# A change to a kernel

A Trainium2 kernel in Tile. Each change is traced through the code before it is run; then its result is given, and at the end why.

## The kernel

This version passes the check below.

~~~python
import math
from contextlib import ExitStack
import concourse.bass as bass
import concourse.tile as tile
from concourse import mybir
from concourse.masks import make_identity, make_lower_triangular, make_upper_triangular
from concourse._compat import with_exitstack
FP = mybir.dt.float32
AF = mybir.ActivationFunctionType
ALU = mybir.AluOpType
AX = mybir.AxisListType
P = 128
NH = 16
DH = 16
LN_EPS = 1e-5
DEN_EPS = 1e-6
def keep_written_order(tc):
    before = {}
    order = mybir.DependencyInfo(mybir.DependencyClass.NoSync, mybir.DependencyReason.DATA)
    for ins in list(tc.nc.cur_bb.bb.instructions):
        if ins.engine in before:
            tc.add_manual_dep(ins, before[ins.engine].name, order, reason="written order")
        before[ins.engine] = ins
@with_exitstack
def kernel_body(
    ctx: ExitStack,
    tc: tile.TileContext,
    x: bass.AP,
    w_attn: bass.AP,
    b_attn: bass.AP,
    w_proj: bass.AP,
    b_proj: bass.AP,
    omega: bass.AP,
    wgT: bass.AP,
    bg: bass.AP,
    wiT: bass.AP,
    woT: bass.AP,
    aT: bass.AP,
    bT: bass.AP,
    cT: bass.AP,
    wmod: bass.AP,
    out: bass.AP,
):
    nc = tc.nc
    B, T, C = x.shape
    KC = C // P
    M = omega.shape[1]
    E = wgT.shape[1]
    ER = aT.shape[1]
    R_ = ER // E
    F = wiT.shape[1]
    NF = F // P
    TB = 512
    NT = TB // P
    NBLK = T // TB
    NG = 4
    HG = NH // NG
    HW = 2 * DH
    CH = 8
    CG = P // 4
    W0, RHO = ER, ER + 1
    TH = TB // 2
    RG = 4
    assert M == P and KC == 2 and C == NH * DH and ER + 2 <= HW and RG * HW == P
    const = ctx.enter_context(tc.tile_pool(name="const", bufs=1))
    work = ctx.enter_context(tc.tile_pool(name="work", bufs=2))
    dram = ctx.enter_context(
        tc.tile_pool(name="dram", bufs=2, space=bass.MemoryType.DRAM)
    )
    psum = ctx.enter_context(tc.tile_pool(name="psum", bufs=4, space=bass.MemoryType.PSUM))
    def mm_tile(name):
        return psum.tile([P, TB], FP, tag="mm", name=name)
    def side_tile(name):
        return psum.tile([P, TB], FP, tag="side", name=name, bufs=2)
    N = B * NBLK
    st = {}
    def load(i, pieces=1):
        b, blk = divmod(i, NBLK)
        xt = work.tile([P, NT, C], FP, tag="xt", name=f"xt{i}", bufs=5)
        src = x[b, blk * TB : (blk + 1) * TB, :].rearrange("(t p) c -> p t c", p=P)
        n = NT // pieces
        for t in range(0, NT, n):
            nc.sync.dma_start(xt[:, t : t + n, :], src[:, t : t + n, :])
        st[i] = {"x": xt}
    w_sb = const.tile([P, KC, 3 * C], FP, name="w_sb")
    wi_sb = const.tile([P, KC, F], FP, name="wi_sb")
    wga_sb = const.tile([P, KC, E + ER], FP, name="wga_sb")
    bg_bc = const.tile([P, E], FP, name="bg_bc")
    bqk = const.tile([P, 4], FP, name="bqk")
    bv_bc = const.tile([P, C], FP, name="bv_bc")
    lb_sb = const.tile([P, F], FP, name="lb_sb")
    los = [const.tile([P, NT, RG, HW], FP, name=f"los{n}") for n in range(2)]
    om = const.tile([P, M], FP, name="om")
    wp_g = [const.tile([P, KC, C], FP, name=f"wp_g{b}") for b in range(B)]
    wo_g = [const.tile([P, NF, C], FP, name=f"wo_g{b}") for b in range(B)]
    bp_g = [const.tile([P, C], FP, name=f"bp_g{b}") for b in range(B)]
    modT = const.tile([P, 12, B], FP, name="modT")
    scale1 = const.tile([P, 2, KC, B], FP, name="scale1")
    ct_sb = const.tile([P, KC, B], FP, name="ct_sb")
    nc.sync.dma_start(ct_sb, cT.rearrange("(k p) b -> p k b", p=P))
    load(0, NT)
    wm = []
    for n in range(6):
        wm.append(work.tile([P, KC, C], FP, tag="g", name=f"wm{n}", bufs=NF))
    wmv = wmod.rearrange("(k p) n -> p k n", p=P)
    wav = w_attn.rearrange("(k p) n -> p k n", p=P)
    for n in (0, 1):
        nc.scalar.dma_start(wm[n], wmv[:, :, n * C : (n + 1) * C])
    cs = const.tile([P, KC, B], FP, name="cs")
    sig = const.tile([P, KC, B], FP, name="sig")
    nc.scalar.activation(sig, ct_sb, AF.Exp, scale=-1.0)
    nc.scalar.dma_start(bqk, b_attn[0 : 2 * C].rearrange("(c p) -> p c", p=P))
    for n in (1, 0):
        nc.scalar.dma_start(w_sb[:, :, n * C : (n + 1) * C], wav[:, :, n * C : (n + 1) * C])
    nc.vector.memset(om, -0.5)
    nc.vector.tensor_scalar_add(sig, sig, 1.0)
    nc.vector.reciprocal(sig, sig)
    nc.vector.tensor_mul(cs, ct_sb, sig)
    for j in range(HG):
        nc.sync.dma_start(om[2 * DH * j : 2 * DH * j + DH, :], omega)
    nc.sync.dma_start(w_sb[:, :, 2 * C : 3 * C], wav[:, :, 2 * C : 3 * C])
    nc.sync.dma_start(bv_bc, b_attn[2 * C : 3 * C].partition_broadcast(P))
    load(1)
    ident = const.tile([P, P], FP, name="ident")
    make_identity(nc, ident)
    lnm = const.tile([P, 1], FP, name="lnm")
    nc.vector.memset(lnm, -0.5 * math.log(M))
    mhalf = const.tile([P, NT], FP, name="mhalf")
    nc.vector.memset(mhalf, -0.5)
    def twice(ap):
        return ap.rearrange("p (j d) -> p j d", d=DH).unsqueeze(2).to_broadcast([P, HG, 2, DH])
    def halves(ap):
        return ap.rearrange("p (j s d) -> p j s d", s=2, d=DH)
    dup = work.tile([P, 2, P], FP, tag="rho", name="dup", bufs=1)
    for g in range(2):
        nc.gpsimd.tensor_copy(halves(dup[:, g, :]), twice(ident[:, g * P // 2 : (g + 1) * P // 2]))
    second_row = work.tile([P, P], FP, tag="kt", name="second_row")
    nc.vector.memset(halves(second_row[:])[:, :, 0, :], 0.0)
    nc.vector.memset(halves(second_row[:])[:, :, 1, :], 1.0)
    on_second = const.tile([P, 2], FP, name="on_second")
    nc.vector.tensor_mul(second_row, second_row, ident)
    nc.vector.tensor_reduce(on_second[:, 0:1], second_row, AX.X, ALU.add)
    nc.vector.tensor_scalar(on_second[:, 1:2], on_second[:, 0:1], -1.0, 1.0, ALU.mult, ALU.add)
    causal = [const.tile([P, P], FP, name=f"causal{n}") for n in range(2)]
    make_upper_triangular(nc, causal[0], val=1.0, diag=True)
    make_lower_triangular(nc, causal[1], val=1.0, diag=True)
    pa = [psum.tile([P, TB], FP, tag=f"pa{n}", name=f"pa{n}", bufs=1) for n in range(2)]
    spread = const.tile([2 * HW, P], FP, name="spread")
    tie = const.tile([P, E, E], FP, name="tie")
    csb = []
    def constants():
        for n in range(2):
            nc.vector.memset(pa[n], 0.0)
            nc.gpsimd.memset(los[n], 0.0)
        for b in range(B):
            csb.append(work.tile([P, KC, P], FP, tag="r", name=f"csb{b}"))
            nc.vector.tensor_copy(csb[b], cs[:, :, b : b + 1].to_broadcast([P, KC, P]))
        for n, w in ((0, W0), (1, RHO)):
            r0 = n * HW
            nc.vector.tensor_copy(
                spread[r0 : r0 + HW, :],
                ident[r0 : r0 + HW, r0 + w : r0 + w + 1].to_broadcast([HW, P]),
            )
        nc.vector.memset(tie, 0.0)
        for e in range(1, E):
            nc.vector.memset(tie[:, e, 0:e], 1.0)
    def load_more(s):
        if s == 0:
            for n in (3, 4, 2, 5):
                nc.sync.dma_start(wm[n], wmv[:, :, n * C : (n + 1) * C])
        elif s == 1:
            for b in range(B):
                nc.sync.dma_start(wp_g[b], w_proj.rearrange("(k p) n -> p k n", p=P))
                nc.sync.dma_start(bp_g[b], b_proj.partition_broadcast(P))
        elif s == 4:
            nc.sync.dma_start(wga_sb[:, :, 0:E], wgT.rearrange("(k p) n -> p k n", p=P))
            nc.sync.dma_start(wga_sb[:, :, E : E + ER], aT.rearrange("(k p) n -> p k n", p=P))
            nc.sync.dma_start(bg_bc, bg.partition_broadcast(P))
        elif s == 5:
            nc.sync.dma_start(wo_g[0], woT.rearrange("(k p) n -> p k n", p=P))
        elif s == 6:
            for j in range(RG):
                nc.sync.dma_start(lb_sb[HW * j : HW * j + ER, :], bT)
        elif s == 8:
            nc.sync.dma_start(wi_sb, wiT.rearrange("(k p) n -> p k n", p=P))
        elif s == 9:
            nc.sync.dma_start(wo_g[1], woT.rearrange("(k p) n -> p k n", p=P))
    def columns(which):
        pm = mm_tile(f"pm{which}")
        pmv = pm[:, 0 : 4 * B].rearrange("p (n b) -> p n b", b=B)
        for n in range(4):
            for k in range(KC):
                nc.tensor.matmul(
                    pmv[:, n, :],
                    wm[3 * which + n // 2][:, k, (n % 2) * P : (n % 2 + 1) * P],
                    cs[:, k, :],
                    start=(k == 0),
                    stop=(k == KC - 1),
                )
        nc.vector.tensor_copy(modT[:, 6 * which : 6 * which + 4, :], pmv)
        nc.vector.tensor_scalar_add(
            scale1[:, which], modT[:, 6 * which + 2 : 6 * which + 4, :], 1.0
        )
    def gate(b, gi):
        pg = mm_tile(f"pg{b}_{gi}")
        for k in range(KC):
            nc.tensor.matmul(
                pg[:, 0:C], csb[b][:, k, :], wm[2 + 3 * gi][:, k, :],
                start=(k == 0), stop=(k == KC - 1),
            )
        gt2 = work.tile([P, 2, C], FP, tag="rho", name=f"gate{b}_{gi}", bufs=1)
        sgn, row = gt2[:, 0, :], gt2[:, 1, :]
        nc.vector.tensor_scalar(sgn, pg[:, 0:C], 0.0, 2.0, ALU.is_ge, ALU.mult)
        nc.vector.tensor_scalar_add(sgn, sgn, -1.0)
        nc.vector.tensor_mul(row, pg[:, 0:C], sgn)
        nc.vector.scalar_tensor_tensor(row, row, 0.25, sgn, ALU.max, ALU.mult)
        if gi == 0:
            nc.vector.tensor_mul(
                wp_g[b], wp_g[b], row.unsqueeze(1).to_broadcast([P, KC, C])
            )
            nc.vector.tensor_mul(bp_g[b], bp_g[b], row)
        else:
            rows_g[b] = row
    rows_g = {}
    def gate_wo(b, f0, f1):
        for f in range(f0, f1, 2):
            nc.vector.tensor_mul(
                wo_g[b][:, f : f + 2, :], wo_g[b][:, f : f + 2, :],
                rows_g[b].unsqueeze(1).to_broadcast([P, 2, C]),
            )
    def ln_stats(src, nm):
        stats = work.tile([P, NT, 6], FP, tag="stats", name=f"stats{nm}")
        mv = work.tile([P, NT, 2], FP, tag="mv", name=f"mv{nm}")
        for t in range(NT):
            nc.vector.bn_stats(stats[:, t, :], src[:, t, :])
            nc.vector.bn_aggr(mv[:, t, :], stats[:, t, :])
        rstd = work.tile([P, NT], FP, tag="rstd", name=f"rstd{nm}")
        nc.vector.tensor_scalar_add(rstd, mv[:, :, 1], LN_EPS)
        nc.gpsimd.tensor_tensor(rstd, rstd, mhalf, ALU.pow)
        return mv, rstd
    def ln_apply(src, mv, rstd, nm):
        xh = work.tile([P, NT, C], FP, tag="xh", name=f"xh{nm}", bufs=1)
        for t in range(NT):
            nc.vector.tensor_scalar(
                xh[:, t, :], src[:, t, :], mv[:, t, 0:1], rstd[:, t : t + 1],
                ALU.subtract, ALU.mult,
            )
        return xh
    def to_channels(src, dst, b, which, nm):
        for k in range(KC):
            pt = (mm_tile if which else side_tile)(f"pt{nm}_{k}")
            for t in range(NT):
                nc.tensor.transpose(
                    pt[:, t * P : (t + 1) * P], src[:, t, k * P : (k + 1) * P], ident
                )
            parts = ((0, 1), (1, -1)) if which == 0 else ((None, 1),)
            for odd, step in parts:
                out, ins = (
                    ap if odd is None else
                    ap.rearrange("p (a o u) -> p a o u", o=2, u=P)[:, :, odd, :]
                    for ap in (dst[:, k, :], pt[:])
                )
                nc.vector.tensor_scalar(
                    out if step > 0 else out[:, :, ::-1], ins,
                    scale1[:, which, k, b : b + 1],
                    modT[:, 6 * which + k, b : b + 1],
                    ALU.mult, ALU.add,
                )
    def norm1_stats(i):
        st[i]["ln"] = ln_stats(st[i]["x"], f"a{i}")
    def norm1(i):
        s = st[i]
        s["xh"] = ln_apply(s["x"], *s["ln"], f"a{i}")
    def add_bias(i):
        s = st[i]
        nc.gpsimd.tensor_add(
            s["x"], s["x"], bp_g[i // NBLK][:].unsqueeze(1).to_broadcast([P, NT, C])
        )
    def channels1(i):
        s = st[i]
        s["hT"] = work.tile([P, KC, TB], FP, tag="hT", name=f"hT{i}", bufs=1)
        to_channels(s["xh"], s["hT"], i // NBLK, 0, f"a{i}")
        s["feat"], s["qd"] = {}, {}
    def query_key(i, n):
        s = st[i]
        pq = side_tile(f"pq{i}_{n}")
        for k in range(KC):
            nc.tensor.matmul(
                pq, w_sb[:, k, n * P : (n + 1) * P], s["hT"][:, k, :],
                start=(k == 0), stop=(k == KC - 1),
            )
        qs = work.tile([P, 2, TB], FP, tag="qs", name=f"qs{i}_{n}")
        nc.vector.tensor_scalar(
            qs[:, 0, :], pq, bqk[:, n : n + 1], 1.0 / math.sqrt(DH), ALU.add, ALU.mult
        )
        nc.scalar.activation(qs[:, 1, :], qs[:, 0, :], AF.Square)
        qd = dram.tile([2 * HG, 2, DH, TB], FP, tag="qd", name=f"qd{i}_{n}", bufs=4)
        nc.sync.dma_start(qd[:, 0], qs[:, 0, :])
        if i == 0:
            nc.scalar.dma_start(qd[:, 1], qs[:, 1, :])
        else:
            nc.sync.dma_start(qd[:, 1], qs[:, 1, :])
        s["qd"][n] = qd
    def bias_twice():
        pb = mm_tile("pb")
        for g in range(2):
            nc.tensor.matmul(pb[:, 4 * g : 4 * g + 4], dup[:, g, :], bqk, start=True, stop=True)
        st["bias"] = const.tile([P, 2, 4], FP, name="bias_twice")
        nc.vector.tensor_copy(st["bias"], pb[:, 0:8].rearrange("p (g n) -> p g n", n=4))
    def weights_twice(g, side, tag):
        wd = work.tile([P, KC, P], FP, tag=tag, name=f"wd{g}{side}", bufs=2 if tag == "y" else 1)
        c0 = side * C + g * P // 2
        for k in range(KC):
            nc.gpsimd.tensor_copy(halves(wd[:, k, :]), twice(w_sb[:, k, c0 : c0 + P // 2]))
        st["wd", g, side] = wd
    def features_at_once(g, side, tag):
        s = st[0]
        pq = mm_tile(f"pd{g}{side}")
        for k in range(KC):
            nc.tensor.matmul(
                pq, st["wd", g, side][:, k, :], s["hT"][:, k, :],
                start=(k == 0), stop=(k == KC - 1),
            )
        z = work.tile(
            [P, 2, TB], FP, tag=tag, name=f"z{g}{side}", bufs=2 if tag == "qs" else 1
        )
        nc.vector.tensor_scalar(
            z[:, 0, :], pq, st["bias"][:, g, 2 * side : 2 * side + 1], 1.0 / math.sqrt(DH),
            ALU.add, ALU.mult,
        )
        nc.scalar.activation(
            z[:, 1, :], z[:, 0, :], AF.Identity, scale=on_second[:, 0:1], bias=on_second[:, 1:2]
        )
        f = work.tile([P, TB], FP, tag=f"f{side}{g}", name=f"f0_{side}{g}", bufs=1)
        nc.vector.tensor_mul(f, z[:, 0, :], z[:, 1, :])
        s["feat"][side, g] = f
    def reload(i, n, hf):
        side, g = divmod(2 * n + hf, NG)
        f = work.tile([P, TB], FP, tag=f"f{side}{g}", name=f"f{i}_{side}{g}", bufs=1)
        nc.sync.dma_start(f, st[i]["qd"][n][hf * HG : (hf + 1) * HG].rearrange("j s d t -> (j s d) t"))
        st[i]["feat"][side, g] = f
    def values(i, t):
        s = st[i]
        if t == 0:
            s["v"] = work.tile([P, NT, NH, HW], FP, tag="v", name=f"v{i}")
            nc.gpsimd.memset(s["v"][:, :, :, DH:HW], 1.0)
        pv = side_tile(f"pv{i}_{t}")
        for k in range(KC):
            nc.tensor.matmul(
                pv[:, 0:C], s["hT"][:, k, t * P : (t + 1) * P], w_sb[:, k, 2 * C : 3 * C],
                start=(k == 0), stop=(k == KC - 1),
            )
        nc.vector.tensor_add(
            s["v"][:, t, :, 0:DH],
            pv[:, 0:C].rearrange("p (h d) -> p h d", d=DH),
            bv_bc[:].rearrange("p (h d) -> p h d", d=DH),
        )
    S, phi, turned, staged, y = {}, {}, {}, {}, {}
    def features(i, g, side):
        f = st[i]["feat"][side, g]
        pps = []
        for j in range(HG):
            pp = mm_tile(f"pp{i}_{g}{j}{side}")
            rs = slice(2 * DH * j, 2 * DH * (j + 1))
            nc.tensor.matmul(
                pp, om[rs, :], f[rs, :], start=True, stop=True, tile_position=(2 * DH * j, 0)
            )
            pps.append(pp)
        return i, g, side, pps
    def exponentials(i, g, side, pps):
        for j in range(HG):
            ph = work.tile(
                [P, TB], FP, tag=f"phi{side}", name=f"phi{i}_{g}{j}{side}", bufs=2 * HG
            )
            nc.scalar.activation(ph, pps[j], AF.Exp, bias=lnm)
            phi[i, g, side, j] = ph
    def carried(i, t):
        return (i % NBLK, t) != (NBLK - 1, NT - 1)
    def keys(i, g, t, tile):
        if not carried(i, t):
            return
        pk = tile(f"pk{i}_{g}{t}")
        for j in range(HG):
            nc.tensor.transpose(
                pk[:, j * P : (j + 1) * P], phi[i, g, 1, j][:, t * P : (t + 1) * P], ident
            )
        turned[i, g, t] = pk
    def keep_keys(i, g, t):
        if (i, g, t) in turned:
            kt = work.tile([P, HG, M], FP, tag="kt", name=f"kt{i}_{g}{t}")
            nc.scalar.copy(kt[:].rearrange("p h m -> p (h m)"), turned[i, g, t])
            turned[i, g, t] = kt
    def scores(*chunks):
        for j in range(HG):
            for i, g, t in sorted(chunks, key=lambda chunk: chunk[2] % 2):
                t0 = t * P
                for c in range(3, -1, -1) if t % 2 else range(4):
                    q0, q1 = (0, (c + 1) * CG) if t % 2 else (c * CG, P)
                    nc.tensor.matmul(
                        pa[t % 2][c * CG : (c + 1) * CG, j * P + q0 : j * P + q1],
                        phi[i, g, 1, j][:, t0 + c * CG : t0 + (c + 1) * CG],
                        phi[i, g, 0, j][:, t0 + q0 : t0 + q1],
                        start=True, stop=True,
                    )
    def mask(i, g, t):
        am = work.tile([P, HG, P], FP, tag="am", name=f"am{i}_{g}{t}")
        nc.vector.tensor_mul(
            am, pa[t % 2][:].rearrange("p (h q) -> p h q", h=HG),
            causal[t % 2][:].unsqueeze(1).to_broadcast([P, HG, P]),
        )
        staged[i, g, t] = am
    def outputs(i, g, ts):
        sums, ys = (side_tile(f"{nm}{i}_{g}{ts[0]}") for nm in ("ps", "py"))
        rows = [slice(j * HW, (j + 1) * HW) for j in range(HG)]
        v = st[i]["v"]
        before, added = [], []
        for t in ts:
            ps, kt = sums[:, (t % 2) * P : (t % 2 + 1) * P], turned.pop((i, g, t), None)
            before.append(None if i % NBLK == 0 and t == 0 else S[g])
            if kt is None:
                continue
            for j in range(HG):
                for c in range(4):
                    cg = slice(c * CG, (c + 1) * CG)
                    nc.tensor.matmul(
                        ps[cg, rows[j]], kt[:, j, cg], v[:, t, g * HG + j, :],
                        start=True, stop=True,
                    )
            S[g] = work.tile([P, P], FP, tag=f"S{g}", name=f"S{i}_{g}{t}", bufs=3)
            added.append((S[g], ps, before[-1]))
        for new, ps, old in added:
            if old is None:
                nc.vector.tensor_copy(new, ps)
            else:
                nc.vector.tensor_add(new, ps, old)
        if ts[0] == 0:
            y[g] = work.tile([P, TB], FP, tag="y", name=f"y{i}_{g}")
        for t, state in zip(ts, before):
            tok = slice(t * P, (t + 1) * P)
            py, am = ys[:, (t % 2) * P : (t % 2 + 1) * P], staged.pop((i, g, t))
            for j in range(HG):
                nc.tensor.matmul(
                    py[rows[j], :], v[:, t, g * HG + j, :], am[:, j, :],
                    start=True, stop=state is None,
                )
            if state is not None:
                for j in range(HG):
                    nc.tensor.matmul(
                        py[rows[j], :], state[:, rows[j]], phi[i, g, 0, j][:, tok],
                        start=False, stop=True,
                    )
        for t in ts:
            tok, py = slice(t * P, (t + 1) * P), ys[:, (t % 2) * P : (t % 2 + 1) * P]
            nc.scalar.copy(y[g][:, tok][:, ::-1] if t % 2 else y[g][:, tok], py)
        if ts[-1] == NT - 1:
            if g == 0:
                st[i]["ydr"] = dram.tile([NG, HG, 2, DH, TB], FP, tag="ydr", name=f"ydr{i}")
            nc.sync.dma_start(st[i]["ydr"][g].rearrange("j s d t -> (j s d) t"), y[g])
    def divide_load(i):
        s = st[i]
        den = work.tile([P, TB // CH], FP, tag="den", name=f"den{i}")
        nc.sync.dma_start(
            den, s["ydr"][:, :, 1, 0, :].rearrange("g j (c t) -> (g j) c t", c=CH)
        )
        num = work.tile([P, KC, TB], FP, tag="num", name=f"num{i}", bufs=1)
        for k in range(KC):
            nc.sync.dma_start(
                num[:, k, :],
                s["ydr"][2 * k : 2 * k + 2, :, 0].rearrange("g j d t -> (g j) d t"),
            )
        s["den"], s["yT"] = den, num
    def divide_invert(i):
        s = st[i]
        den = s["den"]
        nc.vector.tensor_scalar_add(den, den, DEN_EPS)
        nc.vector.reciprocal(den, den)
        rdr = dram.tile([NH, TB], FP, tag="rdr", name=f"rdr{i}")
        nc.sync.dma_start(rdr[:].rearrange("h (c t) -> (h c) t", c=CH), den)
        inv = work.tile([P, KC, TB], FP, tag="xh", name=f"inv{i}", bufs=1)
        for k in range(KC):
            nc.sync.dma_start(
                inv[:, k, :],
                rdr[k * 8 : (k + 1) * 8, :].unsqueeze(1).to_broadcast([8, DH, TB]),
            )
        s["inv"] = inv
    def divide(i):
        s = st[i]
        for k in range(KC):
            nc.vector.tensor_mul(s["yT"][:, k, :], s["yT"][:, k, :], s["inv"][:, k, :])
    def project(i, t0, t1):
        s = st[i]
        for t in range(t0, t1):
            po = side_tile(f"po{i}_{t}")
            for k in range(KC):
                nc.tensor.matmul(
                    po[:, 0:C], s["yT"][:, k, t * P : (t + 1) * P], wp_g[i // NBLK][:, k, :],
                    start=(k == 0), stop=(k == KC - 1),
                )
            nc.vector.tensor_add(s["x"][:, t, :], po[:, 0:C], s["x"][:, t, :])
    def norm2_stats(i):
        st[i]["ln"] = ln_stats(st[i]["x"], f"f{i}")
    def norm2(i):
        st[i]["xh"] = ln_apply(st[i]["x"], *st[i]["ln"], f"f{i}")
    def channels2(i):
        h2 = work.tile([P, KC, TB], FP, tag="h2", name=f"h2_{i}", bufs=1)
        to_channels(st[i]["xh"], h2, i // NBLK, 1, f"f{i}")
        st[i]["h2"] = h2
    def router(i):
        s = st[i]
        pr = side_tile(f"pr{i}")
        prv = pr[:, 0 : NT * (E + ER)].rearrange("p (t n) -> p t n", n=E + ER)
        for t in range(NT):
            for k in range(KC):
                for c in range(4):
                    t0 = t * P + c * CG
                    nc.tensor.matmul(
                        prv[c * CG : (c + 1) * CG, t, :],
                        s["h2"][:, k, t0 : t0 + CG], wga_sb[:, k, :],
                        start=(k == 0), stop=(k == KC - 1),
                    )
        lo = work.tile([P, NT, E, R_], FP, tag="lo", name=f"lo{i}")
        nc.vector.tensor_copy(
            lo[:].rearrange("p t e r -> p t (e r)"), prv[:, :, E : E + ER]
        )
        sc = work.tile([P, NT, E], FP, tag="sc", name=f"sc{i}")
        nc.vector.tensor_add(
            sc, prv[:, :, 0:E], bg_bc[:].unsqueeze(1).to_broadcast([P, NT, E])
        )
        red = work.tile([P, NT, 1], FP, tag="red", name=f"red{i}")
        nc.vector.tensor_reduce(red, sc, AX.X, ALU.max)
        nc.vector.tensor_tensor(sc, sc, red[:].to_broadcast([P, NT, E]), ALU.subtract)
        nc.scalar.activation(sc, sc, AF.Exp)
        s["lo"], s["sc"] = lo, sc
    def choose(i):
        s = st[i]
        lo, sc = s["lo"], s["sc"]
        tot = work.tile([P, NT, 1], FP, tag="tot", name=f"tot{i}")
        nc.vector.tensor_reduce(tot, sc, AX.X, ALU.add)
        nc.vector.reciprocal(tot, tot)
        nc.vector.tensor_mul(sc, sc, tot[:].to_broadcast([P, NT, E]))
        other = sc[:].unsqueeze(2).to_broadcast([P, NT, E, E])
        own = sc[:].unsqueeze(3).to_broadcast([P, NT, E, E])
        gt = work.tile([P, NT, E, E], FP, tag="gt", name=f"gt{i}")
        eq = work.tile([P, NT, E, E], FP, tag="eq", name=f"eq{i}")
        nc.vector.tensor_tensor(gt, other, own, ALU.is_gt)
        nc.vector.tensor_tensor(eq, other, own, ALU.is_equal)
        nc.vector.tensor_mul(eq, eq, tie[:].unsqueeze(1).to_broadcast([P, NT, E, E]))
        nc.vector.tensor_add(gt, gt, eq)
        rank = work.tile([P, NT, E], FP, tag="rank", name=f"rank{i}")
        nc.vector.tensor_reduce(rank, gt, AX.X, ALU.add)
        sel = work.tile([P, 2, NT, E], FP, tag="sel", name=f"sel{i}")
        for sl in range(2):
            nc.vector.scalar_tensor_tensor(
                sel[:, sl], rank, float(sl), sc, ALU.is_equal, ALU.mult
            )
        wt = work.tile([P, 2, NT, 1], FP, tag="wt", name=f"wt{i}")
        nc.vector.tensor_reduce(wt[:, :, :, 0], sel, AX.X, ALU.add)
        is2 = work.tile([P, NT, E], FP, tag="is2", name=f"is2{i}")
        nc.vector.tensor_scalar(is2, rank, 1.0, None, ALU.is_equal)
        nc.vector.tensor_mul(sel[:, 1], is2, wt[:, 0].to_broadcast([P, NT, E]))
        nc.vector.tensor_tensor(sel[:, 1], sel[:, 1], sel[:, 0], ALU.subtract)
        for n in range(2):
            nc.vector.tensor_mul(
                los[n][:, :, 0, 0:ER].rearrange("p t (e r) -> p t e r", r=R_),
                lo, sel[:, n].unsqueeze(3).to_broadcast([P, NT, E, R_]),
            )
        nc.vector.tensor_copy(los[0][:, :, 0, W0 : W0 + 1], wt[:, 0])
        inv = work.tile([P, NT, 1], FP, tag="iw", name=f"iw{i}")
        nc.vector.reciprocal(inv, wt[:, 0])
        nc.vector.tensor_mul(los[0][:, :, 0, RHO : RHO + 1], wt[:, 1], inv)
        for n in range(2):
            nc.vector.tensor_copy(
                los[n][:, :, 1:RG, 0 : RHO + 1],
                los[n][:, :, 0:1, 0 : RHO + 1].to_broadcast([P, NT, RG - 1, RHO + 1]),
            )
    def low_rank(i):
        s = st[i]
        s["lT"] = []
        for n in range(2):
            pl = mm_tile(f"pl{i}_{n}")
            for t in range(NT):
                nc.tensor.transpose(
                    pl[:, t * P : (t + 1) * P],
                    los[n][:, t].rearrange("p j r -> p (j r)"), ident,
                )
            lT = work.tile([P, TB], FP, tag=f"lT{n}", name=f"lT{i}_{n}", bufs=1)
            nc.scalar.copy(lT, pl)
            s["lT"].append(lT)
    def weigh(i):
        s = st[i]
        pw = []
        for n in range(2):
            pw.append(mm_tile(f"pw{i}_{n}"))
            rs = slice(HW * n, HW * (n + 1))
            nc.tensor.matmul(
                pw[n], spread[rs, :], s["lT"][0][rs, :],
                start=True, stop=True, tile_position=(HW * n, 0),
            )
        for k in range(KC):
            nc.vector.tensor_mul(s["h2"][:, k, :], s["h2"][:, k, :], pw[0])
        rho = work.tile([P, TB], FP, tag="rho", name=f"rho{i}", bufs=1)
        nc.scalar.copy(rho, pw[1])
        s["rho"], s["g"], s["unit"] = rho, {}, {}
    def low_step(s, n, banks, f0, ts):
        for j, ph in enumerate(banks):
            rs = slice(HW * j, HW * j + ER)
            nc.tensor.matmul(
                ph, lb_sb[rs, (f0 + j) * P : (f0 + j + 1) * P], s["lT"][n][rs, ts],
                start=False, stop=True, skip_group_check=True, tile_position=(HW * j, 0),
            )
    def hidden(i, u, banks=None):
        s = st[i]
        f0, t0 = RG * (u % 2), TH * (u // 2)
        ts = slice(t0, t0 + TH)
        banks = [b[:, 0:TH] for b in banks or [mm_tile(f"ph{i}_{u}{j}") for j in range(RG)]]
        for j, ph in enumerate(banks):
            f = f0 + j
            for k in range(KC):
                nc.tensor.matmul(
                    ph, wi_sb[:, k, f * P : (f + 1) * P], s["h2"][:, k, ts],
                    start=(k == 0), stop=False, skip_group_check=True,
                )
        s["unit"][u] = (banks, f0, ts)
    def first(i, u):
        s = st[i]
        banks, f0, ts = s["unit"][u]
        low_step(s, 0, banks, f0, ts)
        r = [
            work.tile([P, 2, TH], FP, tag="r", name=f"r{i}_{u}{n}") for n in range(2)
        ]
        for j, ph in enumerate(banks):
            nc.scalar.activation(r[j // 2][:, j % 2, :], ph, AF.Relu)
        s["unit"][u] = (banks, f0, ts, r)
    def second(i, u):
        s = st[i]
        banks, f0, ts, r = s["unit"].pop(u)
        low_step(s, 1, banks, f0, ts)
        for j, ph in enumerate(banks):
            f = f0 + j
            if f not in s["g"]:
                s["g"][f] = work.tile([P, TB], FP, tag="g", name=f"g{i}_{f}", bufs=NF)
            g = s["g"][f][:, ts]
            nc.vector.scalar_tensor_tensor(g, ph, 0.0, s["rho"][:, ts], ALU.max, ALU.mult)
            nc.gpsimd.tensor_add(g, g, r[j // 2][:, j % 2, :])
    def finish(i, t, tile=side_tile):
        s = st[i]
        po = tile(f"pf{i}_{t}")
        for f in range(NF):
            nc.tensor.matmul(
                po[:, 0:C], s["g"][f][:, t * P : (t + 1) * P], wo_g[i // NBLK][:, f, :],
                start=(f == 0), stop=(f == NF - 1),
            )
        nc.vector.tensor_add(s["x"][:, t, :], po[:, 0:C], s["x"][:, t, :])
    def store(i):
        b, blk = divmod(i, NBLK)
        nc.sync.dma_start(
            out[b, blk * TB : (blk + 1) * TB, :].rearrange("(t p) c -> p t c", p=P),
            st.pop(i)["x"],
        )
    def finish_last(i, t, f0, f1, banks={}):
        b, blk = divmod(i, NBLK)
        s = st[i]
        if f0 == 0:
            banks[t] = mm_tile(f"pf{i}_{t}")
        po = banks[t][:, 0:C]
        for f in range(f0, f1):
            nc.tensor.matmul(
                po, s["g"][f][:, t * P : (t + 1) * P], wo_g[b][:, f, :],
                start=(f == 0), stop=(f == NF - 1), skip_group_check=True,
            )
        if f1 == NF:
            nc.vector.tensor_add(s["x"][:, t, :], po, s["x"][:, t, :])
            r0 = blk * TB + t * P
            nc.sync.dma_start(out[b, r0 : r0 + P, :], s["x"][:, t, :])
    norm1_stats(0)
    columns(0)
    norm1(0)
    for g, side, tag in ((0, 1, "y"), (0, 0, "y"), (1, 1, "lT0"), (1, 0, "lT1")):
        weights_twice(g, side, tag)
    channels1(0)
    bias_twice()
    features_at_once(0, 1, "qs")
    features_at_once(0, 0, "qs")
    features_at_once(1, 1, "num")
    exponentials(*features(0, 0, 1))
    features_at_once(1, 0, "h2")
    constants()
    values(0, 0)
    exponentials(*features(0, 0, 0))
    query_key(0, 3)
    query_key(0, 1)
    for n, hf in ((3, 0), (1, 0), (3, 1), (1, 1)):
        reload(0, n, hf)
    values(0, 1)
    scores((0, 0, 0), (0, 0, 1))
    mask(0, 0, 0)
    mask(0, 0, 1)
    exponentials(*features(0, 1, 1))
    norm1_stats(1)
    norm1(1)
    PAIRS = NG * NT // 2
    def run_full(i, k, turn):
        a, p, q = i + 1, i - 1, i - 2
        late = a == N
        unit = None
        if (q >= 0 and k < 3) or (p >= 0 and k == 7):
            unit = (q, k + 1) if k < 3 else (p, 0)
        n = ({1: 2, 2: 0, 3: 3, 7: 1} if i == 0 else {0: 2, 1: 0, 2: 3, 7: 1}).get(k)
        if i == 0 and k == 0:
            values(0, 2)
            values(0, 3)
        if a < N and k == (i == 0):
            channels1(a)
        if p >= 0 and k == 3:
            project(p, 0, NT)
            norm2_stats(p)
        if q >= 0:
            t = ({4: 2, 5: 3} if late else {4: 0, 5: 1, 6: 2, 7: 3}).get(k)
            if t is not None:
                finish(q, t)
                if t == 3:
                    store(q)
        if p >= 0:
            if k == 4:
                channels2(p)
            elif k == 6:
                low_rank(p)
            elif k == 7:
                weigh(p)
        if unit and k == 0:
            hidden(*unit)
        if a < N and n is not None:
            query_key(a, n)
        if unit and k:
            hidden(*unit)
        if unit:
            first(*unit)
        if late and k in (1, 2):
            finish(q, k - 1)
        if i == 0:
            if k in (4, 5):
                gate(k - 4, 0)
            elif k == 6:
                columns(1)
        t = ({4: 0, 5: 1, 6: 2, 7: 3} if i == 0 else {0: 0, 1: 1, 2: 2, 7: 3}).get(k)
        if a < N and t is not None:
            values(a, t)
        turn(side_tile if unit else mm_tile)
        if unit:
            second(*unit)
    def amid(i, k):
        a, p = i + 1, i - 1
        if 0 <= p < N:
            if k == 0:
                divide_invert(p)
            elif k == 1:
                divide(p)
            elif k == 3:
                norm2(p)
        if a < N:
            for kk, n, hf in (
                (2, 2, 0), (2, 2, 1), (3, 0, 0), (3, 0, 1), (4, 3, 0), (4, 3, 1), (7, 1, 0), (7, 1, 1),
            ):
                if kk == k:
                    reload(a, n, hf)
        if i == 1:
            if 1 <= k <= 6:
                gate_wo((k - 1) // 3, *((0, 4), (4, 6), (6, 8))[(k - 1) % 3])
            if k in (0, 3):
                gate(k // 3, 1)
    def behind(i, k):
        a, p = i + 1, i - 1
        if 0 <= p < N and k == 5:
            choose(p)
        if i + 2 < N:
            if k == 1:
                load(i + 2)
            elif k == 5:
                norm1_stats(i + 2)
            elif k == 6:
                norm1(i + 2)
        if a < N and k == 6:
            if i == 0:
                add_bias(0)
            add_bias(a)
        if i < N and k == PAIRS - 1:
            divide_load(i)
    def chunk_at(n):
        i, n = divmod(n, NG * NT)
        return i, *divmod(n, NT)
    TOTAL = N * NG * NT
    for i in range(N):
        for k in range(PAIRS):
            n = (i * PAIRS + k) * 2
            g, t = k // 2, 2 * (k % 2)
            def turn(tile):
                for one in (t, t + 1):
                    keys(i, g, one, tile)
                for one in (t, t + 1):
                    keep_keys(i, g, one)
            run_full(i, k, turn)
            if k == 5 and i:
                router(i - 1)
            following = [chunk_at(m) for m in (n + 2, n + 3)] if n + 2 < TOTAL else []
            if following:
                scores(*following)
            outputs(i, g, (t, t + 1))
            gi, gg = divmod(n // NT + 1 + k % 2, NG)
            if gi < N:
                exponentials(*features(gi, gg, k % 2))
            for chunk in following:
                mask(*chunk)
            amid(i, k)
            if i == 0:
                load_more(2 * k)
                load_more(2 * k + 1)
            behind(i, k)
    p, q = N - 1, N - 2
    def other_set(name):
        return pa + [side_tile(f"{name}{n}") for n in range(2)]
    hidden(q, 1, other_set("last1"))
    first(q, 1)
    divide_invert(p)
    hidden(q, 2)
    second(q, 1)
    first(q, 2)
    hidden(q, 3, other_set("last3"))
    second(q, 2)
    first(q, 3)
    finish(q, 0, mm_tile)
    second(q, 3)
    divide(p)
    project(p, 0, NT)
    norm2_stats(p)
    norm2(p)
    finish(q, 1)
    channels2(p)
    finish(q, 2)
    router(p)
    choose(p)
    finish(q, 3)
    store(q)
    low_rank(p)
    weigh(p)
    hidden(p, 0)
    first(p, 0)
    hidden(p, 1, other_set("end1"))
    second(p, 0)
    first(p, 1)
    hidden(p, 2)
    second(p, 1)
    first(p, 2)
    hidden(p, 3, other_set("end3"))
    second(p, 2)
    first(p, 3)
    finish_last(p, 0, 0, NF)
    second(p, 3)
    finish_last(p, 1, 0, NF)
    for f0 in (0, RG):
        for t in (2, 3):
            finish_last(p, t, f0, f0 + RG)
    keep_written_order(tc)
def kernel(**inputs):
    import numpy as _np
    import concourse.bacc as _bacc
    import concourse.tile as _tile
    from concourse import mybir as _mybir
    from concourse.bass_utils import run_bass_kernel_spmd as _run
    a = {k: _np.asarray(v) for k, v in inputs.items()}
    lora_a, lora_b = a["L0_ffn_A"], a["L0_ffn_B"]
    laid = {
        "x": a["L0_attn_x"],
        "w_attn": a["L0_attn_W_attn"],
        "b_attn": a["L0_attn_b_attn"],
        "w_proj": a["L0_attn_W_proj"],
        "b_proj": a["L0_attn_b_proj"],
        "omega": a["L0_attn_omega"],
        "wgT": a["L0_ffn_Wg"].T,
        "bg": a["L0_ffn_bg"],
        "wiT": a["L0_ffn_Wi"].T,
        "woT": a["L0_ffn_Wo"].T,
        "aT": lora_a.reshape(-1, lora_a.shape[-1]).T,
        "bT": lora_b.transpose(0, 2, 1).reshape(-1, lora_b.shape[1]),
        "cT": a["L0_c"].T,
        "wmod": a["L0_wmod"],
    }
    nc = _bacc.Bacc("TRN2", target_bir_lowering=False, num_devices=1)
    arrays, args = {}, []
    for name, v in laid.items():
        v = _np.ascontiguousarray(v)
        arrays[f"in_{name}_dram"] = v
        args.append(
            nc.dram_tensor(
                f"in_{name}_dram", v.shape, _mybir.dt.from_np(v.dtype), kind="ExternalInput"
            ).ap()
        )
    shape = a["L0_attn_x"].shape
    args.append(
        nc.dram_tensor("out_0_dram", shape, _mybir.dt.float32, kind="ExternalOutput").ap()
    )
    with _tile.TileContext(nc) as tc:
        kernel_body(tc, *args)
    r = _run(nc, [arrays], core_ids=[0])
    return r.results[0]["out_0_dram"]
~~~

## The check

Each version is built for the chip and then run in the instruction-level simulator with its race detector on. The run must end, and the outputs must be finite and agree with the reference within bounds. A version can fail by a data race, a semaphore race, a deadlock, NaN or inf, wrong values, a read of memory that it has not written, or a refusal by the build. The simulator fills memory that was never written with NaN and refuses most reads of bytes that still belong to an earlier tile. Tile gives a tile its slot at its first write; tiles of one tag take their slots in the order in which the code first writes them, while other ready work may be reordered; a deadlock over slots is found when the kernel is built.

## Change 1, to the kernel above

~~~diff
--- before.py
+++ after.py
@@ -697,7 +697,6 @@
     mask(0, 0, 1)
     exponentials(*features(0, 1, 1))
     norm1_stats(1)
-    norm1(1)
     PAIRS = NG * NT // 2
     def run_full(i, k, turn):
         a, p, q = i + 1, i - 1, i - 2
@@ -711,6 +710,9 @@
             values(0, 3)
         if a < N and k == (i == 0):
             channels1(a)
+        turned_here = (i, k) in ((0, 1), (1, 0), (1, 4), (1, 6))
+        if turned_here:
+            turn(mm_tile if k < 2 else side_tile)
         if p >= 0 and k == 3:
             project(p, 0, NT)
             norm2_stats(p)
@@ -723,10 +725,14 @@
         if p >= 0:
             if k == 4:
                 channels2(p)
-            elif k == 6:
+            elif k == (6 if q >= 0 else 7):
                 low_rank(p)
-            elif k == 7:
-                weigh(p)
+        if p >= 0 and q < 0 and k == 7:
+            turn(side_tile)
+            query_key(a, n)
+            turned_here, n = True, None
+        if p >= 0 and k == 7:
+            weigh(p)
         if unit and k == 0:
             hidden(*unit)
         if a < N and n is not None:
@@ -737,15 +743,18 @@
             first(*unit)
         if late and k in (1, 2):
             finish(q, k - 1)
+        t = ({4: 0, 5: 1, 6: 2, 7: 3} if i == 0 else {0: 0, 1: 1, 2: 2, 7: 3}).get(k)
+        if a < N and t is not None:
+            values(a, t)
         if i == 0:
             if k in (4, 5):
                 gate(k - 4, 0)
             elif k == 6:
                 columns(1)
-        t = ({4: 0, 5: 1, 6: 2, 7: 3} if i == 0 else {0: 0, 1: 1, 2: 2, 7: 3}).get(k)
-        if a < N and t is not None:
-            values(a, t)
-        turn(side_tile if unit else mm_tile)
+        elif i == 1 and k in (1, 4):
+            gate(k // 4, 1)
+        if not turned_here:
+            turn(side_tile if unit else mm_tile)
         if unit:
             second(*unit)
     def amid(i, k):
@@ -766,8 +775,6 @@
         if i == 1:
             if 1 <= k <= 6:
                 gate_wo((k - 1) // 3, *((0, 4), (4, 6), (6, 8))[(k - 1) % 3])
-            if k in (0, 3):
-                gate(k // 3, 1)
     def behind(i, k):
         a, p = i + 1, i - 1
         if 0 <= p < N and k == 5:
@@ -811,6 +818,8 @@
             for chunk in following:
                 mask(*chunk)
             amid(i, k)
+            if i == 0 and k == 0:
+                norm1(1)
             if i == 0:
                 load_more(2 * k)
                 load_more(2 * k + 1)
~~~

### Trace

1. The hunks in order.
- H1: `norm1(1)` leaves the prologue. Tag "xh" (`bufs=1`), key `st[1]["xh"]`.
- H2: `turn` runs early at (i,k) = (0,1), (1,0) with `mm_tile`, and at (1,4), (1,6) with `side_tile`. Tags "mm" (4 slots), "side" (2), "kt" (2).
- H3: for i = 1, `low_rank(0)` moves from k = 6 to k = 7, followed by `turn(side_tile)`, `query_key(2, 1)`, then `weigh(0)`. Tags "mm", "side", "lT0", "lT1", "qs", "rho", buffer `los`.
- H4: `values` moves ahead of the gates; `gate(b, 1)` is called in `run_full` at (1,1) and (1,4). Tags "side", "mm", "rho" (`bufs=1`), `rows_g`.
- H5: the `gate(k // 3, 1)` call leaves `amid`.
- H6: `norm1(1)` is called after `amid(0, 0)`.

Sizes: NT = 4, PAIRS = 8, NF = 8, B = 2. T is not printed; the loops are run for N > 2. `keep_written_order` holds each engine to the written order, so each slot's previous readers must be written before the new tile's first write, or sit on an engine that is not blocked by it.

2. H1 and H6: who writes `st[1]["xh"]` before its first read? The reader is `channels1(a)` under `k == (i == 0)`, that is (0,1). `norm1(1)` at the end of (0,0) is earlier. Its input `s["ln"]` comes from `norm1_stats(1)`, still in the prologue. Is the "xh" slot free? `xha0` was last read by the transposes of `channels1(0)`. The next "xh" tile is `xha2` from `norm1(2)` at (0,6), after the reads at (0,1). "mv" and "rstd" have two slots: a0, a1, then a2 at (0,5) takes a0's. `add_bias(1)` changes `st[1]["x"]` only at (0,6), after `ln_apply` has read it. The move is harmless.

3. H2, inputs. Does `keys(i, g, ...)` find `phi[i, g, 1, j]`? That entry is written by `exponentials(*features(gi, gg, k % 2))` at the end of an earlier trip, or in the prologue for (0,0) and (0,1). `run_full` itself writes no `phi`, so moving `turn` inside it reads the same tiles. Each trip still has exactly one `turn`, guarded by `if not turned_here`.

4. H2, slots.
- (0,1): the "mm" tiles from the end of (0,0) are four `pp`, all read by `exponentials` on ScalarE. `pk0_02` and `pk0_03` take the first two slots; the `keep_keys` copies follow the exponentials on ScalarE. The two `kt` tiles replace those of t = 0, 1, whose readers are the matmuls in `outputs` of (0,0), written earlier. `channels1(1)` uses `side_tile` (which = 0), so no third claim arises on "mm".
- (1,0): the same pattern after `channels1(2)`. `unit` is None since q = -1. `query_key(2, 2)` and `values(2, 0)` then take "side" slots last read by the `to_channels` VectorE ops.
- (1,4): two `pk` fill both "side" slots. Their predecessors `ps`, `py` of (1,3) are read by `tensor_add` and `nc.scalar.copy` inside `outputs`, written before. Both `pk` are copied out by `keep_keys` inside the same `turn`, before the next side tile (`ps` of this trip). `channels2(0)` takes two "mm" tiles and `gate(1, 1)` a third.
- (1,6): i = 1, t = 0, so both chunks are carried; two `pk` in "side", released within `turn`. Nothing else in that `run_full` allocates, as `low_rank` has left.
No slot waits on a later-written instruction.

5. H3 at (1,7). If `carried(1, 3)` is false, `keys` returns and `keep_keys` finds no entry, so only one `pk` exists; both cases fit.
- "mm" sequence: `pl0_0`, `pl0_1`, `pw0_0`, `pw0_1`, then four `ph0_0j`. `pl` are read by `nc.scalar.copy(lT, pl)`, `pw[0]` by the `tensor_mul` on `h2`, `pw[1]` by `nc.scalar.copy(rho, pw[1])`. All four reads are written before `hidden`, and none needs a `ph`. All four slots therefore free up.
- "side" sequence: `pk`, `pk`, `pq2_1`, `pv2_3`. `pq` waits for the first `keep_keys` copy; `pv` takes the second's slot.
- Is `query_key(a, n)` safe without `a < N`? p >= 0 and q < 0 give i = 1, a = 2, n = 1 from `{..., 7: 1}`. With N > 2 `st[2]` exists from `load(2)` at (0,1) and `hT2` from (1,0). Setting `n = None` stops the second call, and `reload(2, 1, hf)` in `amid(1, 7)` finds `qd[1]`.
- `low_rank(0)` reads `los`, written by `choose(0)` at (1,5); the next writer is `choose(1)` at (2,5). Its `lT` tiles are first read by `weigh(0)`, written after it. For i >= 2 the condition gives k = 6 and `weigh` at k = 7, as before.

6. H4, `values` before the gates at i = 0. At (0,4) and (0,5) `values(1, t)` uses a side tile, `w_sb`, `bv_bc` and `hT1`; `gate` uses an "mm" tile, `csb`, `wm[2]`. No buffer is shared. `wm[2]` is loaded at s = 0 and `wp_g` at s = 1, both in (0,0).

7. H4 and H5: is `rows_g[b]` written before `gate_wo` reads it, and does the single "rho" slot last?
- `gate(k // 4, 1)`: k = 1 gives b = 0, k = 4 gives b = 1.
- `gate_wo` in `amid(1, k)`: k = 1, 2, 3 give b = 0 with (0,4), (4,6), (6,8); k = 4, 5, 6 give b = 1.
- `run_full(1, 1)` precedes `amid(1, 1)`, so `rows_g[0]` is set for the first use. `run_full(1, 4)` precedes `amid(1, 4)`, so `rows_g[1]` is too.
- Tag "rho": `gate0_1` is last read in `amid(1, 3)`; `gate1_1` is first written at (1,4) on VectorE, after those reads in written order. It is last read in `amid(1, 6)`; `rho0` is written at (1,7).
- `wo_g[0]`, `wo_g[1]` load at s = 5, 9 of i = 0, and are first used by `finish` at i = 2.

8. Do the later gates hold other slots too long? `csb0`, `csb1` occupy both "r" slots until (1,1) and (1,4); the first `r` tiles come from `first(0, 0)` at (1,7). `wm[5]` holds a "g" slot until (1,4); the first `g` tile comes from `second(0, 0)` at (1,7). At (1,1) the "mm" order is `pg0_1`, then two `pk`; `pg` is read by three VectorE ops in `gate`. Accumulation: `start=(k == 0)` opens `pg` in a tile of its own, and no other group shares its bank.

9. Legality and space. No instruction changes operands; `pk` in `side_tile` has the same [128, 512] fp32 shape as in `mm_tile`, one bank. No tag or `bufs` changes, so PSUM stays at 4 + 2 + 2 = 8 banks. Tile draws the semaphores from the traced accesses, and the change writes none by hand.

10. Weighing. No stale read, missing key or slot cycle turned up. The riskiest new access is `gate1_1` taking the one "rho" slot at (1,4); it is closed by `gate_wo((k - 1) // 3, ...)`, which ends batch 0 at k = 3. Second comes the unguarded `query_key(a, n)`, which needs N > 2. The version should pass.

Verdict before the run: it passes the check (chance of passing: 90 in 100).

### Result

The version passed the check.

## Why change 1 passed

A near version deadlocked:

~~~text
DeadlockException: Deadlock detected!
Tile rho0_2674 (needed by I-2675, InstTensorCopy from kernel.py::602) is waiting for a slot of tag 'rho' of pool 'work' (bufs=1); all of that tag's slots are held by gate1_1_2288.
Tile ph0_03_2679 (needed by I-2686, InstMatmult from kernel.py::619) is waiting for a slot of tag 'mm' of pool 'psum' (bufs=4); all of that tag's slots are held by ph0_00_2676, ph0_01_2677, ph0_02_2678, pw0_1_2670.
If the tiles on a line above must be live at the same time, raise bufs= for their tag or give some of them another tag.
  line 912, in kernel: with _tile.TileContext(nc) as tc:
~~~

From that version to this one:

~~~diff
--- before.py
+++ after.py
@@ -752,5 +752,5 @@
             elif k == 6:
                 columns(1)
-        elif i == 1 and k in (1, 5):
+        elif i == 1 and k in (1, 4):
             gate(k // 4, 1)
         if not turned_here:
@@ -774,8 +774,6 @@
                     reload(a, n, hf)
         if i == 1:
-            if k in (2, 3, 4):
-                gate_wo(0, *((0, 4), (4, 6), (6, 8))[k - 2])
-            elif k in (5, 6, 7):
-                gate_wo(1, *((0, 4), (4, 6), (6, 8))[k - 5])
+            if 1 <= k <= 6:
+                gate_wo((k - 1) // 3, *((0, 4), (4, 6), (6, 8))[(k - 1) % 3])
     def behind(i, k):
         a, p = i + 1, i - 1
~~~

The fragile place is the tag "rho" (`bufs=1`). Its one slot passes from `gate0_1` to `gate1_1` and then to the `rho` tile of `weigh(0)` at (1,7). The deciding rule comes from the code and the message. `keep_written_order` fixes each engine's order, and under a `bufs=1` tag a tile gets the slot only after the last read of the tile before it. So a holder's last read must be written before the next tile's first write, or sit on an engine that is not blocked by it. The line `if 1 <= k <= 6:` does this. Batch 0 ends at k = 3, before `gate(k // 4, 1)` at k = 4, and batch 1 ends at k = 6.

The near version ran the last `gate_wo(1, ...)` in `amid(1, 7)`, after `weigh(0)`. The message shows `rho0_2674` waiting on `gate1_1_2288`. The copy into `rho` is the only reader of `pw[1]`, so `pw0_1_2670` keeps one of the four "mm" slots and `ph0_03_2679` gets none. The message does not name the closing edge. It is likely VectorE: the ops of `second(0, 0)` need `rho` and the `ph` banks, and they are written ahead of that last `gate_wo`. Tile found this while building, so no program reached a chip.

The trace in hindsight. Step 7 decided it: `gate1_1` "is last read in `amid(1, 6)`; `rho0` is written at (1,7)". That handover is the one the near version broke. Step 5 covered its "mm" side: the read of `pw[1]` is written before `hidden`. Four details of the trace are false, and none changes the verdict. Step 3 limits the prologue's `phi[i, g, 1, j]` to (0,0) and (0,1), but `exponentials(*features(0, 1, 1))` in the prologue also serves (0,2) and (0,3). Step 5 has `weigh(0)` read the `lT` tiles first, but it reads only `lT[0]`; `lT[1]` is first read in `second(0, 0)`. Step 7 says both `wo_g` tiles are first used by `finish` at i = 2, but `gate_wo` reads and scales them at i = 1, and `finish(0, t)` at i = 2 reads only `wo_g[0]`. Step 8 counts three VectorE reads of `pg`; `gate` has two, the first `tensor_scalar` into `sgn` and the `tensor_mul` into `row`. Step 10 ranked the handover at (1,4) as the riskiest; the near version's deadlock came at the (1,7) handover, which the same `gate_wo` lines close. Steps 1 and 5 assumed N > 2, and step 1 took NF = 8, without the shapes being printed. The pass settles that the unguarded `query_key(a, n)` finds `st[2]` at the checked shape. The case N = 2 was not run.

To carry over. When a change moves the writer or the readers of a tile under a `bufs=1` tag in a kernel held to written order, list that tag's holders trip by trip. Confirm that each holder's last read is written before the next holder's first write, at every handover, including the one to a different function's tile.
